# A change to a kernel

A Trainium2 kernel in Tile for eight cores. Each change is traced through the code before it is run; then its result is given, and at the end why.

## The inputs

From the reference program:

~~~python
kernel_name = 'mk_adj_preln_d2_adj_r2_e12f38'
~~~

The reference program's inputs, by name, type and shape, before any split over the cores:

~~~text
x: bfloat16 [10000, 128]
adj: bfloat16 [10000, 10000]
L0_gnn_item_feat: bfloat16 [10000, 128]
L0_gnn_W_item: bfloat16 [128, 128]
L0_gnn_b_item: bfloat16 [128]
L0_gnn_W_user: bfloat16 [128, 128]
L0_gnn_b_user: bfloat16 [128]
L1_gnn_gcn_w: bfloat16 [128, 128]
L1_gnn_gcn_b: bfloat16 [128]
L1_gnn_ln_g: bfloat16 [128]
L1_gnn_ln_b: bfloat16 [128]
L1_gnn_w_in: bfloat16 [128, 512]
L1_gnn_conv_w: bfloat16 [256, 4]
L1_gnn_conv_b: bfloat16 [256]
L1_gnn_w_xp: bfloat16 [256, 40]
L1_gnn_w_dt: bfloat16 [8, 256]
L1_gnn_b_dt: bfloat16 [256]
L1_gnn_A_log: bfloat16 [256, 16]
L1_gnn_D_skip: bfloat16 [256]
L1_gnn_w_out: bfloat16 [256, 128]
~~~

## The kernel

This version passes the check below. Lines that stand in the diff are not repeated here, as marked.

~~~python
import numpy as np
import concourse.bass as bass
from concourse import mybir
BF = mybir.dt.bfloat16
F32 = mybir.dt.float32
ACT = mybir.ActivationFunctionType
ALU = mybir.AluOpType
GROUPS = [list(range(8))]
# ... lines 9 to 25 stand in the diff
    slot = {}
    ld_end = []
    dma = t_dma
    for b in range(4):
        dma += LD
# ... lines 31 to 60 stand in the diff
                t = ld_end[nextb] + 2.0 if nextb < len(ld_end) else 1e9
                if rb == 0:
                    if len(free) >= 5:
                        t = max(t, sorted(free)[4][0])
                    else:
                        ok = False
                if ok:
                    cand.append((max(eng[e], t), 1, t, ("tr", c, rb)))
            if e == "PE":
                if nextp1 < NCH and ("tr", nextp1) in done:
                    t = max(done["tr", nextp1] + .2, h0)
                    cand.append((max(eng[e], t), 1, t, ("p1", nextp1)))
                for (i, m) in p2_left:
                    if ("p1", i) in done and ("H1", 2 * m) in done and ("H1", 2 * m + 1) in done:
                        t = max(done["H1", 2 * m], done["H1", 2 * m + 1], done["p1", i])
                        cand.append((max(eng[e], t), 2, (i, m), ("p2", i, m)))
            if cand:
                first = min(c[0] for c in cand)
                cand = [c for c in cand if c[0] <= first + 1e-9]
                cand.sort(key=lambda c: c[1])
                lo = [c for c in cand if c[1] == cand[0][1]]
                lo.sort(key=lambda c: c[2])
                pick = lo[0]
                if best is None or pick[0] < best[0]:
                    best = (pick[0], e, pick[3])
        t, e, job = best
# ... lines 87 to 95 stand in the diff
                free.sort()
                for m in range(5):
                    slot[c, m] = free.pop(0)[1]
            eng[e] = t + TR
            out.append((t, "tr", (c, rb)))
            nextb += 1
            if len(ld_end) < nb:
                dma = max(dma, eng[e]) + LD
                ld_end.append(dma)
            if rb == 3:
                done["tr", c] = eng[e]
        elif job[0] == "p1":
            c = job[1]
            eng[e] = t + P1
            out.append((t, "p1", c))
            done["p1", c] = eng[e]
            nextp1 += 1
            add(CH, 0, c, max(eng[e] + .2, done.get("h0T", 1e6)))
        else:
            i, m = job[1:]
            eng[e] = t + P2
            out.append((t, "p2", (i, m)))
            p2_left.remove((i, m))
            free.append((eng[e], slot[i, m]))
            p2_cnt[i] += 1
# ... lines 121 to 127 stand in the diff
    adj = ins["adj"]
    pid = nc.partition_id()
    rowbase = nc.snap(pid * W)
    haloexpr = nc.s_assert_within(nc.snap((pid > 0) * (pid * W - 3)), 0, 8747)
    ident_d = nc.inline_tensor(np.eye(128, dtype=np.float32), name="ident_c")
    mk = np.zeros((8, 128, 16), np.float32)
    for c in range(8):
        mk[c, :, 0:8] = (np.arange(8) < c).astype(np.float32)[None, :]
        mk[c, :, 8] = 1.0 if c > 0 else 0.0
    mask_d = nc.inline_tensor(mk, name="mask_c")
    keep_cm = tc.sbuf_pool(name="keep", bufs=1, side="left")
# ... lines 139 to 144 stand in the diff
    pm = pm_cm.__enter__()
    pa_cm = tc.psum_pool(name="pa", bufs=1, side="right", reuse_waits="tile")
    pa = pa_cm.__enter__()
    def misc(shape, dt, name):
        return pm.tile(shape, dt, name=name, tag="misc", bufs=3)
    def load(name, shape, ap, dt=BF, eng=None):
        t = keep.tile(shape, dt, name=name)
        (eng or nc.gpsimd).dma_start(t[:], ap)
        return t
    def chunked(t, src, eng):
        for two in range(2):
            sl = slice(64 * two, 64 * two + 64)
            eng.dma_start(t[sl, 0:9, :], src[0:1152, :].rearrange("(k m two) d -> two m k d", m=64, two=2)[two])
            eng.dma_start(t[sl, 9, :], src[1122:1250, :].rearrange("(m two) d -> two m d", two=2)[two])
    warm = keep.tile([128, 2], F32, name="warm")
    nc.vector.memset(warm[:, 0:1], 1.0)
    nc.scalar.activation(warm[:, 1:2], warm[:, 0:1], ACT.Abs_reciprocal_sqrt)
    identf = keep.tile([128, 128], F32, name="identf")
    nc.scalar.dma_start(identf[:], ident_d[:, :])
    item = stp.tile([128, NCH, 128], BF, name="item", tag="item")
    chunked(item, ins["L0_gnn_item_feat"], nc.sync)
    wi = load("wi", [128, 128], ins["L0_gnn_W_item"][:, :], eng=nc.scalar)
    bi = load("bi", [1, 128], ins["L0_gnn_b_item"][:].unsqueeze(0), eng=nc.scalar)
    xin = stp.tile([128, NCH, 128], BF, name="xin")
    wu = load("wu", [128, 128], ins["L0_gnn_W_user"][:, :], eng=nc.scalar)
    bu_b = load("bu_b", [128, 1], ins["L0_gnn_b_user"][:].rearrange("(p o) -> p o", o=1), eng=nc.scalar)
    bu = keep.tile([128, 1], F32, name="bu")
    nc.vector.tensor_copy(bu[:], bu_b[:])
    An = keep.tile([128, 2, 16], F32, name="An")
    def load_rows(raw, dst_r0, n, row):
        for a in range(4):
            nc.sync.dma_start(
                raw[32 * a + dst_r0: 32 * a + dst_r0 + n, :], adj[bass.ds(row, n), 2500 * a: 2500 * (a + 1)]
            )
    def load_block(c, rb):
        raw = stp.tile([128, 2500], BF, name="raw", tag="raw", bufs=4)
        r0 = START[c] + 32 * rb
        if c == 9 and rb == 0:
            load_rows(raw, 0, 3, haloexpr)
            load_rows(raw, 3, 29, rowbase + r0 + 3)
        else:
            load_rows(raw, 0, 32, rowbase + r0)
        return raw
    ident = keep.tile([128, 128], BF, name="ident")
    nc.vector.tensor_copy(ident[:], identf[:])
    ones = keep.tile([1, 512], BF, name="ones")
    nc.vector.memset(ones[:], 1.0)
    epst = keep.tile([128, 1], F32, name="epst")
    nc.vector.memset(epst[:], EPS)
    nhalf = keep.tile([128, 1], F32, name="nhalf")
    nc.vector.memset(nhalf[:], -0.5)
    T = tpool.tile([128, NSP, 8, 128, 2], BF, name="T")
    H1 = tpool.tile([128, NCH, 2, 4, 128], BF, name="H1")
    H0 = stp.tile([128, NCH, 2, 4, 128], BF, name="H0")
    mine0 = stp.tile([128, NCH, 128], BF, name="mine0", tag="mine")
    x1 = keep.tile([128, NCH, 128], F32, name="x1")
    hT = keep.tile([128, 3 + W], BF, name="hT")
    p2 = [pa.tile([128, 4, 128], F32, name="p2_%d" % i) for i in range(3)]
    for i in range(3):
        nc.vector.memset(p2[i][:], 0.0)
    def transposed(src, name):
        ps = misc([128, 128], BF, name + "p")
# ... lines 207 to 219 stand in the diff
    cc = coll_cm.__enter__()
    def send(dst, src, sem, pattern, **sizes):
        return cc.remote_dma_broadcast_einops(dst, src, remote_sem=sem, repeat=pattern, sizes=sizes or None)
    sched_cm = tc.manual_schedule(
        engines={mybir.EngineType.PE, mybir.EngineType.DVE, mybir.EngineType.Activation, mybir.EngineType.Pool}
    )
    sched_cm.__enter__()
    wiT = stp.tile([128, 128], BF, name="wiT")
    nc.vector.tensor_copy(wiT[:], transposed(wi[:], "wiT")[:])
    tot = 0
    for k0 in range(0, NCH, 4):
        n = min(4, NCH - k0)
        itp = misc([128, 4, 128], BF, "itp")
        itT = stp.tile([128, 4, 128], BF, name="itT", tag="itT", bufs=2)
        ps = misc([128, 4, 128], F32, "hps")
        for j in range(n):
            nc.tensor.transpose(itp[:, j, :], item[:, k0 + j, :], ident[:])
        nc.vector.tensor_copy(itT[:, 0:n, :], itp[:, 0:n, :])
        for j in range(n):
            nc.tensor.matmul(ps[:, j, :], itT[:, j, :], wiT[:], start=True, stop=False)
            nc.tensor.matmul(ps[:, j, :], ones[:, 0:128], bi[:], start=False, stop=True)
        nc.scalar.copy(mine0[:, k0:k0 + n, :], ps[:, 0:n, :])
        if k0 + n == NCH:
            nc.vector.memset(mine0[0:15, 9, :], 0.0)
            nc.vector.memset(mine0[64:79, 9, :], 0.0)
        for j in range(n):
            tot += send(H0[:, k0 + j].rearrange("p a b d -> p (a b) d"), mine0[:, k0 + j, :], cc.sems[NCH], "R (e q) d -> S (R q) e d", e=8, q=16)
    cc.wait_inc(cc.sems[NCH], tot, acquire=[H0[:]])
    mine1 = stp.tile([128, NCH, 128], BF, name="mine1", tag="mine")
    wuT = stp.tile([128, 128], BF, name="wuT")
    nc.vector.tensor_copy(wuT[:], transposed(wu[:], "wuT")[:])
    late = []
    defer = []
    def later(name, shape, ap):
        t = keep.tile(shape, BF, name=name)
        defer.append((t[:], ap))
        return t
    def f32col(name, ap2d, shape):
        raw = keep.tile(shape, BF, name=name + "_b")
        defer.append((raw[:], ap2d))
        t = keep.tile(shape, F32, name=name)
        late.append((t, raw))
        return t
    mask = keep.tile([128, 16], F32, name="mask")
    defer.append((mask[:], mask_d[bass.ds(pid, 1), :, :].rearrange("o p k -> (o p) k")))
    gw = later("gw", [128, 128], ins["L1_gnn_gcn_w"][:, :])
    gb = later("gb", [1, 128], ins["L1_gnn_gcn_b"][:].unsqueeze(0))
    lg = f32col("lg", ins["L1_gnn_ln_g"][:].rearrange("(p o) -> p o", o=1), [128, 1])
    lb = f32col("lb", ins["L1_gnn_ln_b"][:].rearrange("(p o) -> p o", o=1), [128, 1])
    cb = f32col("cb", ins["L1_gnn_conv_b"][:].rearrange("(s p) -> p s", p=128), [128, 2])
    bdt = f32col("bdt", ins["L1_gnn_b_dt"][:].rearrange("(s p) -> p s", p=128), [128, 2])
    Dk = f32col("Dk", ins["L1_gnn_D_skip"][:].rearrange("(s p) -> p s", p=128), [128, 2])
    Al = f32col("Al", ins["L1_gnn_A_log"][:, :].rearrange("(s p) n -> p s n", p=128), [128, 2, 16])
    w_in = later("w_in", [128, 512], ins["L1_gnn_w_in"][:, :])
    w_xp = later("w_xp", [128, 2, 40], ins["L1_gnn_w_xp"][:, :].rearrange("(s p) f -> p s f", p=128))
    w_dt = later("w_dt", [8, 256], ins["L1_gnn_w_dt"][:, :])
    w_out = later("w_out", [128, 2, 128], ins["L1_gnn_w_out"][:, :].rearrange("(s p) f -> p s f", p=128))
    cwb = stp.tile([128, 1024], BF, name="cwb")
    defer.append((cwb[:], ins["L1_gnn_conv_w"][:, :].rearrange("c k -> (c k)").unsqueeze(0).to_broadcast([128, 1024])))
    wk = keep.tile([128, 4, 256], BF, name="wk")
    lbm = keep.tile([128, 2], F32, name="lbm")
    diagD = keep.tile([128, 2, 128], BF, name="diagD")
    def late_constants():
        for t, raw in late:
            nc.gpsimd.tensor_copy(t[:], raw[:])
        for k in range(4):
            nc.gpsimd.tensor_tensor(
                wk[:, k, :], w_in[:, 0:256], cwb[:].rearrange("p (c k) -> p k c", k=4)[:, k, :], op=ALU.mult
            )
        nc.gpsimd.tensor_tensor(lbm[:, 0:1], lg[:], mask[:, 8:9], op=ALU.mult)
        nc.gpsimd.tensor_tensor(lbm[:, 1:2], lb[:], mask[:, 8:9], op=ALU.mult)
        for s in range(2):
# ... lines 292 to 298 stand in the diff
    nm0 = stp.tile([128, NCH], F32, name="nm0")
    h0 = stp.tile([128, NCH, 128], BF, name="h0", tag="item")
    h0T = stp.tile([128, NCH, 128], BF, name="h0T")
    def do_xs(_):
        for k in range(NCH):
            stats(xin[:, k, :], mv0[:, k, :])
    def do_xr(_):
        nc.scalar.activation(rs0[:], mv0[:, :, 1], ACT.Abs_reciprocal_sqrt, bias=epst[:], scale=1.0)
    def do_xn(_):
        nc.vector.scalar_tensor_tensor(nm0[:], mv0[:, :, 0], -1.0, rs0[:], op0=ALU.mult, op1=ALU.mult)
    def do_xa(_):
        for k in range(NCH):
            nc.scalar.activation(h0[:, k, :], xin[:, k, :], ACT.Relu, bias=nm0[:, k:k + 1], scale=rs0[:, k:k + 1])
    def do_xt(_):
        st["xt"] = []
        for k0 in range(0, NCH, 5):
            tp = misc([128, 5, 128], BF, "h0p")
            for k in range(5):
                nc.tensor.transpose(tp[:, k, :], h0[:, k0 + k, :], ident[:])
            st["xt"].append(tp)
    def do_xd(_):
        for i, tp in enumerate(st["xt"]):
            nc.scalar.copy(
# ... lines 322 to 327 stand in the diff
        raw = raws.pop(key)
        nxt = 4 * c + rb + 4
        rf = raw[:].bitcast(F32).rearrange("p (R x) -> p R x", R=2)
        for m, j0, nt, s in [(0, 0, 8, 0), (1, 0, 8, 128), (2, 0, 8, 256), (3, 0, 8, 384), (4, 0, 4, 512), (4, 4, 4, 561)]:
            o = T[:, slot[c, m]].bitcast(F32).rearrange("p t i r -> p t (i r)")
            nc.vector.transpose(
                o[:, j0:j0 + nt, 32 * rb:32 * (rb + 1)],
                rf[:, :, s:s + 16 * nt].rearrange("p R (t q) -> p t R q", q=16),
            )
        if nxt < 4 * NCH:
            raws[divmod(nxt, 4)] = load_block(*divmod(nxt, 4))
    def do_p1(c):
        p1 = pa.tile([128, 128], F32, name="p1", tag="p1", bufs=2)
        for jc in range(NCH):
            for t in range(4):
                for par in range(2):
                    nc.tensor.matmul(
                        p1[:], H0[:, jc, par, t, :], T[:, slot[c, jc // 2], (jc % 2) * 4 + t, :, par],
                        start=(jc == 0 and t == 0 and par == 0), stop=False,
                    )
        st["p1", c] = p1
    def do_relu(c):
        p1 = st.pop(("p1", c))
        nc.tensor.matmul(p1[:], wuT[:], h0T[:, c, :], start=False, stop=True)
        rT = stp.tile([128, 128], BF, name="rT", tag="rT", bufs=2)
        nc.scalar.activation(
            rT[:].rearrange("p (two m) -> p m two", two=2), p1[:].rearrange("p (m two) -> p m two", two=2),
            ACT.Relu, bias=bu[:], scale=1.0,
        )
        st["rT", c] = rT
    def do_xp(c):
        xp = misc([128, 128], F32, "xp")
        nc.tensor.matmul(xp[:], st.pop(("rT", c))[:], ident[:], start=True, stop=False)
# ... lines 361 to 367 stand in the diff
        st["r", c] = rstd(st["mv", c][:, 1:2], 1, "rs1")
    def do_xc(c):
        xc = stp.tile([128, 128], F32, name="xc", tag="xc", bufs=2)
        nc.vector.tensor_scalar(xc[:], st["xp", c][:], st["mv", c][:, 0:1], 0.0, op0=ALU.subtract, op1=ALU.max)
        if c == 9:
            nc.vector.memset(xc[0:15, :], 0.0)
            nc.vector.memset(xc[64:79, :], 0.0)
        st["xc", c] = xc
    def do_mn(c):
        nc.scalar.activation(mine1[:, c, :], st["xc", c][:], ACT.Copy, scale=st["r", c][:])
        inc = send(H1[:, c].rearrange("p a b d -> p (a b) d"), mine1[:, c, :], cc.sems[c], "R (e q) d -> S (R q) e d", e=8, q=16)
        cc.wait_inc(cc.sems[c], inc, acquire=[H1[:, c]])
        nc.scalar.copy(x1[:, c, :], st["xp", c][:])
    def do_p2(key):
        ic, m = key
        sl = slot[ic, m]
        dst = p2[ic % 3][:, ic // 3, :]
        for jt in range(8):
            for par in range(2):
                nc.tensor.matmul(
                    dst, H1[:, 2 * m + jt // 4, par, jt % 4, :], T[:, sl, jt, :, par],
# ... lines 389 to 395 stand in the diff
        g = misc([128, 128], F32, "g")
        nc.tensor.matmul(g[:], st["z2", ic][:], gw[:], start=True, stop=False)
# ... lines 398 to 414 stand in the diff
        st["tp", ic] = transposed(st["hn", ic][:], "hn")
    def do_ht(ic):
        tp = st["tp", ic]
        lo = 0
        if ic == 9:
# ... lines 420 to 426 stand in the diff
    chunked(xin, ins["x"], nc.sync)
    for (_, nm, key) in order:
        steps[nm](key)
        if (nm, key) == ("mn", 0):
            for dst, src in defer:
# ... lines 432 to 489 stand in the diff
                yp[:, s * W + t0:s * W + t0 + n], diagD[:, s, :], u[s][:, t0:t0 + n],
                start=(n > 286), stop=False, skip_group_check=True,
            )
    def accum(s, lhsT, src, stop):
        for (t0, n) in YT[s]:
            nc.tensor.matmul(
                yp[:, s * W + t0:s * W + t0 + n], lhsT, src[:, t0:t0 + n],
# ... lines 497 to 514 stand in the diff
                hm[:, s], sa[:, :, s * GN:(s + 1) * GN].rearrange("p k n -> p n k"),
                mask[:, 0:8].unsqueeze(1).to_broadcast([128, GN, 8]), op=ALU.mult,
            )
            nc.vector.tensor_tensor(
                Pm[:, s], Sm[:, s, :].unsqueeze(1).to_broadcast([128, GN, 8]),
                An[:, s, n0:n0 + GN].unsqueeze(2).to_broadcast([128, GN, 8]), op=ALU.mult,
            )
        nc.scalar.activation(Pm[:], Pm[:], ACT.Exp)
        nc.vector.memset(Pm[:, :, :, 0:1], 0.0)
        fl = "p s n k -> p (s n k)"
        nc.vector.tensor_tensor_scan(
            hin[:].rearrange(fl), Pm[:].rearrange(fl), hm[:].rearrange(fl), 0.0, op0=ALU.mult, op1=ALU.add
        )
# ... lines 528 to 564 stand in the diff
                waiting = None
        inc = send(st_all[g][:], st_out[:], cc.sems[g], "R p f -> S p R f")
        cc.wait_inc(cc.sems[g], inc, acquire=[st_all[g][:]])
        if waiting:
# ... lines 569 to 575 stand in the diff
    for c in range(NCH):
        o = mm()
        for two in range(2):
            for s in range(2):
                nc.tensor.matmul(
                    o[64 * two:64 * two + 64, 0:128],
# ... lines 582 to 588 stand in the diff
        cc.wait_inc(sem, inc, acquire=[fa[:, c]])
    for c in range(NCH):
        lo = 15 if c == 9 else 0
        dst = out[:, :].rearrange("(R w) d -> w R d", R=8)[START[c]:START[c] + 128].rearrange("(m two) R d -> two m R d", two=2)
        for two in range(2):
# ... lines 594 to 601 stand in the diff
~~~

## The check

Each version is built for the chip and then run in the instruction-level simulator with its race detector on. The run must end, and the outputs must be finite and agree with the reference within bounds. A version can fail by a data race, a semaphore race, a deadlock, NaN or inf, wrong values, a read of memory that it has not written, or a refusal by the build. The simulator fills memory that was never written with NaN and refuses most reads of bytes that still belong to an earlier tile. Tile gives a tile its slot at its first write; tiles of one tag take their slots in the order in which the code first writes them, while other ready work may be reordered; a deadlock over slots is found when the kernel is built.

## Change 1, to the kernel above

~~~diff
--- before.py
+++ after.py
@@ -9,17 +9,18 @@
 W = 1250
 NCH = 10
 START = [128 * k for k in range(9)] + [1122]
-NSP = 28
+NSP = 27
+UNITS = 4
 EPS = 1e-5
 PB = [(0, 448), (448, 448), (896, 354)]
 CARRY = [7, 6, 3]
 def input_shard_spec():
     c8 = ("core_a", "core_b", "hbm")
     return {"x": (c8, None), "L0_gnn_item_feat": (c8, None)}
-def plan(nsp, h0=27.0, t_dma=19.0, lat=4.5):
+def plan(nsp, units, h0=27.0, t_dma=19.0, lat=4.5):
     LD, TR, P1, P2 = 2.1, 1.78, 5.45, 1.07
     nb = 4 * NCH
-    eng = {"PE": 22.0, "DVE": 21.0, "ACT": 22.0}
+    eng = {"PE": 22.0, "DVE": 21.0, "ACT": 22.0, "POOL": 22.0}
     done = {}
     out = []
     free = [(0.0, i) for i in range(nsp)]
@@ -31,30 +32,69 @@
         ld_end.append(dma)
     p2_left = [(i, m) for i in range(NCH) for m in range(5)]
     p2_cnt = [0] * NCH
-    chains = {}
     nextb = 0
     nextp1 = 0
-    pend = {"PE": [], "DVE": [], "ACT": []}
-    CH = [("relu", "ACT", .3), ("xp", "PE", .2), ("st", "DVE", .3), ("rs", "ACT", .22), ("xc", "DVE", .27), ("mn", "ACT", .5)]
-    GC = [("z2", "ACT", .3), ("g", "PE", .2), ("rr", "ACT", .3), ("stg", "DVE", .3), ("rsg", "ACT", .22), ("hn", "DVE", .2),
-          ("tp", "PE", .1), ("ht", "ACT", .3)]
-    XL = [("xs", "DVE", 3.4), ("xr", "ACT", .22), ("xn", "DVE", .1), ("xa", "ACT", 4.0), ("xt", "PE", 1.2), ("xd", "ACT", 1.8)]
+    table = [None]
+    pend = {e: [] for e in eng}
+    CH = [("relu", "ACT", .3), ("xp", "PE", .2), ("st", "DVE", .3), ("rs", "POOL", .8), ("xc", "DVE", .27), ("mn", "ACT", .5)]
+    GC = [("z2", "ACT", .2), ("g", "PE", .2), ("rr", "ACT", .2), ("stg", "DVE", .35), ("rsg", "POOL", .8), ("hn", "DVE", .27),
+          ("tp", "PE", .1), ("ht", "DVE", .3)]
+    XL = [("xs", "DVE", 3.4), ("xr", "POOL", 1.0), ("xn", "DVE", .1), ("xa", "ACT", 4.0), ("xt", "PE", 1.2), ("xd", "ACT", 1.8)]
+    UC = [("cv", "PE", .95), ("u", "ACT", .52, "silu")]
+    ZC = [("zm", "PE", .25), ("sz", "ACT", .45, "silu")]
+    DB = [("dbm", "PE", .5), ("dbc", "DVE", .55)]
+    DTC = [("dtm", "PE", .25), ("dt", "ACT", .52, "sp"), ("v", "DVE", .55)]
+    MU = [("ma", "ACT", .95, "exp"), ("mb", "DVE", .55), ("ms", "DVE", 1.95), ("mh", "DVE", .55)]
+    blocks = [set(range(4)), set(range(7)), set(range(NCH))]
+    opened = set()
+    fin = {}
+    def tick(kind, key, need, t):
+        s = fin.setdefault(kind, {})
+        s[key] = t
+        return all(k in s for k in need)
     def add(seq, idx, key, t):
         if idx < len(seq):
-            nm, e, d = seq[idx]
+            nm, e, d = seq[idx][:3]
             pend[e].append((t, nm, d, seq, idx, key))
-        elif seq is CH:
+            return
+        if seq is CH:
             done["H1", key] = t + lat
         elif seq is XL:
             done["h0T"] = t
             pend["ACT"] = [(max(t, q[0]) if q[0] < 1e6 else t,) + q[1:] for q in pend["ACT"]]
+        elif seq is GC:
+            tick("gc", key, [], t)
+            for b, need in enumerate(blocks):
+                if b not in opened and need <= set(fin["gc"]):
+                    opened.add(b)
+                    for s in range(2):
+                        add(UC, 0, (b, s), t)
+        elif seq is UC:
+            b = key[0]
+            if tick("uc", key, [(b, 0), (b, 1)], t):
+                add(DB, 0, b, t)
+                for s in range(2):
+                    add(ZC, 0, (b, s), t)
+        elif seq is DB:
+            done["dbc", key] = t
+            for s in range(2):
+                add(DTC, 0, (key, s), t)
+        elif seq is DTC:
+            if key[0] < 2 and tick("dt", key, [(b, s) for b in range(2) for s in range(2)], t):
+                for k in range(units):
+                    add(MU, 0, k, max(t, done["dbc", 1] + 3.5))
     add(XL, 0, 0, t_dma + 4 * LD + 4.0)
     while p2_left or any(pend.values()) or nextp1 < NCH:
         best = None
-        for e in ("PE", "DVE", "ACT"):
+        for e in eng:
             cand = []
             for it in pend[e]:
-                cand.append((max(eng[e], it[0]), 0, it[0], ("p", it)))
+                late = 3 if it[3] is MU else 0
+                t = max(eng[e], it[0])
+                spec = it[3][it[4]]
+                if len(spec) > 3 and spec[3] != table[0]:
+                    t += 1.28
+                cand.append((t, late, (it[0], it[5] if late else 0), ("p", it)))
             if e == "DVE" and nextb < nb:
                 c, rb = divmod(nextb, 4)
                 ok = True
@@ -87,9 +127,12 @@
         if job[0] == "p":
             it = job[1]
             pend[e].remove(it)
+            spec = it[3][it[4]]
+            if len(spec) > 3:
+                table[0] = spec[3]
             eng[e] = t + it[2]
             out.append((t, it[1], it[5]))
-            add(it[3], it[4] + 1, it[5], eng[e] + .3)
+            add(it[3], it[4] + 1, it[5], eng[e] + (.1 if it[3] is MU and e == "DVE" else .3))
         elif job[0] == "tr":
             c, rb = job[1:]
             if rb == 0:
@@ -121,7 +164,10 @@
             if p2_cnt[i] == 5:
                 add(GC, 0, i, eng[e] + .2)
     out.sort(key=lambda o: o[0])
-    return out, slot
+    last = [slot[i, m] for i in (9, 8, 7) for m in range(5)]
+    last = list(dict.fromkeys(last + list(range(nsp))))
+    phys = {s: k for k, s in enumerate(last)}
+    return out, {k: phys[s] for k, s in slot.items()}
 def kernel(tc, ins, outs):
     nc = tc.nc
     out = outs[0]
@@ -139,6 +185,9 @@
     keep = keep_cm.__enter__()
     tp_cm = tc.sbuf_pool(name="tp", bufs=1, side="left", reuse_waits="tile")
     tpool = tp_cm.__enter__()
+    dr_cm = tc.tile_pool(name="dr", bufs=1, space=bass.MemoryType.DRAM)
+    dr = dr_cm.__enter__()
+    dbc_d = dr.tile([40, W], BF, name="dbc_d")
     st_cm = tc.sbuf_pool(name="st", bufs=1, side="right", reuse_waits="tile")
     stp = st_cm.__enter__()
     pm_cm = tc.psum_pool(name="pm", bufs=1, side="left")
@@ -207,13 +256,13 @@
         nc.tensor.transpose(ps[:], src, ident[:])
         return ps
     def rstd(mv, n, name):
-        r = stp.tile([128, n], F32, name=name, tag="rstd%d" % n, bufs=3)
-        ve = stp.tile([128, n], F32, name=name + "e", tag="rstde%d" % n, bufs=3)
+        r = keep.tile([128, n], F32, name=name, tag="rstd%d" % n, bufs=3)
+        ve = keep.tile([128, n], F32, name=name + "e", tag="rstde%d" % n, bufs=3)
         nc.gpsimd.tensor_scalar(ve[:], mv, EPS, None, op0=ALU.add)
         nc.gpsimd.tensor_tensor(r[:], ve[:], nhalf[:], op=ALU.pow)
         return r
     def stats(src, mv):
-        st = stp.tile([128, 6], F32, name="bst", tag="bst", bufs=4)
+        st = keep.tile([128, 6], F32, name="bst", tag="bst", bufs=4)
         nc.vector.bn_stats(st[:], src)
         nc.vector.bn_aggr(mv, st[:])
     coll_cm = tc.collective(replica_groups=GROUPS, shared_outs=[H0[:], H1[:]], sems=NCH + 1)
@@ -292,7 +341,7 @@
             nc.gpsimd.tensor_scalar(diagD[:, s, :], ident[:], Dk[:, s:s + 1], None, op0=ALU.mult)
         nc.scalar.activation(An[:], Al[:], ACT.Exp)
         nc.gpsimd.tensor_scalar(An[:], An[:], -1.0, None, op0=ALU.mult)
-    order, slot = plan(NSP)
+    order, slot = plan(NSP, UNITS)
     st = {}
     mv0 = stp.tile([128, NCH, 2], F32, name="mv0")
     rs0 = stp.tile([128, NCH], F32, name="rs0")
@@ -322,6 +371,105 @@
                 h0T[:, 5 * i:5 * i + 5, :].rearrange("p k (m two) -> p k two m", two=2),
                 tp[:].rearrange("p k (two m) -> p k two m", two=2),
             )
+    flat = T[:].rearrange("p s t i r -> p (s t i r)")
+    base = [15 * 2048]
+    def carve(count, n=W, dt_=BF):
+        res = []
+        for _ in range(count):
+            o = base[0]
+            if dt_ == F32:
+                o += o % 2
+                res.append(flat[:, o:o + 2 * n].bitcast(F32))
+                base[0] = o + 2 * n
+            else:
+                res.append(flat[:, o:o + n])
+                base[0] = o + n
+        assert base[0] <= NSP * 2048, base
+        return res
+    A_ = carve(2, W, F32)
+    B_ = carve(2)
+    Bb_ = carve(2)
+    Cb_ = carve(3)
+    H_ = carve(2)
+    E_ = carve(2)
+    HC_ = carve(4)
+    EC_ = [flat[:, k * W:(k + 1) * W] for k in range(24)]
+    W0 = PB[1][0] + PB[1][1]
+    def mm():
+        return misc([128, 512], F32, "mm")
+    def do_cv(key):
+        blk, s = key
+        t0, n = PB[blk]
+        q = mm()
+        for k in range(4):
+            nc.tensor.matmul(q[:, 0:n], wk[:, k, s * 128:(s + 1) * 128], hT[:, t0 + k:t0 + k + n], start=(k == 0), stop=(k == 3))
+        st["cv", key] = q
+    def do_u(key):
+        blk, s = key
+        t0, n = PB[blk]
+        nc.scalar.activation(u[s][:, t0:t0 + n], st.pop(("cv", key))[:, 0:n], ACT.Silu, bias=cb[:, s:s + 1], scale=1.0)
+    def do_zm(key):
+        blk, s = key
+        t0, n = PB[blk]
+        q = mm()
+        nc.tensor.matmul(q[:, 0:n], w_in[:, 256 + s * 128:256 + (s + 1) * 128], hT[:, 3 + t0:3 + t0 + n], start=True, stop=True)
+        st["zm", key] = q
+    def do_sz(key):
+        blk, s = key
+        t0, n = PB[blk]
+        nc.scalar.activation(sz[s][:, t0:t0 + n], st.pop(("zm", key))[:, 0:n], ACT.Silu)
+    def do_dbm(blk):
+        t0, n = PB[blk]
+        q = mm()
+        for s in range(2):
+            nc.tensor.matmul(q[0:40, 0:n], w_xp[:, s, :], u[s][:, t0:t0 + n], start=(s == 0), stop=(s == 1))
+        st["dbm", blk] = q
+    def do_dbc(blk):
+        t0, n = PB[blk]
+        nc.vector.tensor_copy(dbc[:, t0:t0 + n], st.pop(("dbm", blk))[0:40, 0:n])
+        nc.sync.dma_start(dbc_d[:, t0:t0 + n], dbc[:, t0:t0 + n])
+        if blk:
+            c0, c1 = (0, W0) if blk == 1 else (W0, W)
+            for n_ in range(UNITS // 2):
+                for dst, row in ((Bb_[n_], 8 + n_), (Cb_[n_], 24 + n_)):
+                    nc.sync.dma_start(dst[:, c0:c1], dbc_d[row:row + 1, c0:c1].to_broadcast([128, c1 - c0]))
+    def do_dtm(key):
+        blk, s = key
+        t0, n = PB[blk]
+        q = mm()
+        nc.tensor.matmul(q[:, 0:n], w_dt[:, s * 128:(s + 1) * 128], dbc[0:8, t0:t0 + n], start=True, stop=True)
+        st["dtm", key] = q
+    def do_dt(key):
+        blk, s = key
+        t0, n = PB[blk]
+        nc.scalar.activation(dt[s][:, t0:t0 + n], st.pop(("dtm", key))[:, 0:n], ACT.Softplus, bias=bdt[:, s:s + 1], scale=1.0)
+    def do_v(key):
+        blk, s = key
+        t0, n = PB[blk]
+        nc.vector.tensor_tensor(v[s][:, t0:t0 + n], dt[s][:, t0:t0 + n], u[s][:, t0:t0 + n], op=ALU.mult)
+    def unit_a(k, c0, c1):
+        n_, s = divmod(k, 2)
+        nc.scalar.activation(A_[k % 2][:, c0:c1], dt[s][:, c0:c1], ACT.Exp, scale=An[:, s, n_:n_ + 1])
+    def unit_b(k, c0, c1):
+        n_, s = divmod(k, 2)
+        nc.vector.tensor_tensor(B_[k % 2][:, c0:c1], v[s][:, c0:c1], Bb_[n_ % 2][:, c0:c1], op=ALU.mult)
+    def unit_h(k):
+        return (H_ + E_)[k] if k < UNITS else H_[k % 2]
+    def unit_s(k, c0, c1):
+        h = unit_h(k)
+        nc.vector.tensor_tensor_scan(
+            h[:, c0:c1], A_[k % 2][:, c0:c1], B_[k % 2][:, c0:c1], h[:, c0 - 1:c0] if c0 else 0.0, op0=ALU.mult, op1=ALU.add
+        )
+    def unit_hc(k, c0, c1):
+        nc.vector.tensor_tensor(HC_[k % 4][:, c0:c1], unit_h(k)[:, c0:c1], Cb_[(k // 2) % 3][:, c0:c1], op=ALU.mult)
+    def do_ma(k):
+        unit_a(k, 0, W0)
+    def do_mb(k):
+        unit_b(k, 0, W0)
+    def do_ms(k):
+        unit_s(k, 0, W0)
+    def do_mh(k):
+        unit_hc(k, 0, W0)
     raws = {}
     def do_tr(key):
         c, rb = key
@@ -361,7 +509,7 @@
         nc.tensor.matmul(xp[:], ident[:], xin[:, c, :], start=False, stop=True)
         st["xp", c] = xp
     def do_st(c):
-        mv = stp.tile([128, 2], F32, name="mv", tag="mv", bufs=4)
+        mv = keep.tile([128, 2], F32, name="mv", tag="mv", bufs=4)
         stats(st["xp", c][:], mv[:])
         st["mv", c] = mv
     def do_rs(c):
@@ -389,7 +537,7 @@
                     start=False, stop=(m == 4 and jt == 7 and par == 1), skip_group_check=True,
                 )
     def do_z2(ic):
-        z2 = stp.tile([128, 128], BF, name="z2", tag="z2", bufs=3)
+        z2 = keep.tile([128, 128], BF, name="z2", tag="z2", bufs=3)
         nc.scalar.copy(z2[:], p2[ic % 3][:, ic // 3, :])
         st["z2", ic] = z2
     def do_g(ic):
@@ -398,17 +546,17 @@
         nc.tensor.matmul(g[:], ones[:, 0:128], gb[:], start=False, stop=True)
         st["g", ic] = g
     def do_rr(ic):
-        rr = stp.tile([128, 128], F32, name="rr", tag="rr", bufs=3)
+        rr = keep.tile([128, 128], F32, name="rr", tag="rr", bufs=3)
         nc.scalar.activation(rr[:], st["g", ic][:], ACT.Relu)
         st["rr", ic] = rr
     def do_stg(ic):
-        mv = stp.tile([128, 2], F32, name="mvg", tag="mv", bufs=4)
+        mv = keep.tile([128, 2], F32, name="mvg", tag="mv", bufs=4)
         stats(st["rr", ic][:], mv[:])
         st["mvg", ic] = mv
     def do_rsg(ic):
         st["rg", ic] = rstd(st["mvg", ic][:, 1:2], 1, "rsg")
     def do_hn(ic):
-        hn = stp.tile([128, 128], BF, name="hn", tag="hn", bufs=3)
+        hn = keep.tile([128, 128], BF, name="hn", tag="hn", bufs=3)
         nc.vector.tensor_scalar(hn[:], st["rr", ic][:], st["mvg", ic][:, 0:1], st["rg", ic][:], op0=ALU.subtract, op1=ALU.mult)
         st["hn", ic] = hn
     def do_tp(ic):
@@ -420,7 +568,7 @@
             nc.vector.tensor_scalar(hT[:, 0:3], tp[:, 0:3], lbm[:, 0:1], lbm[:, 1:2], op0=ALU.mult, op1=ALU.add)
             lo = 30
         r0 = 3 + START[ic]
-        nc.scalar.activation(hT[:, r0 + lo:r0 + 128], tp[:, lo:128], ACT.Identity, bias=lb[:], scale=lg[:])
+        nc.vector.tensor_scalar(hT[:, r0 + lo:r0 + 128], tp[:, lo:128], lg[:], lb[:], op0=ALU.mult, op1=ALU.add)
     steps = {k[3:]: f for k, f in list(locals().items()) if k.startswith("do_")}
     for b in range(4):
         raws[divmod(b, 4)] = load_block(*divmod(b, 4))
@@ -432,58 +580,26 @@
                 nc.gpsimd.dma_start(dst, src)
         if (nm, key) == ("mn", 2):
             late_constants()
+        if (nm, key) == ("mn", 9):
+            st_cm.__exit__(None, None, None)
+            pr_cm = tc.sbuf_pool(name="pr", bufs=1, side="right", reuse_waits="tile")
+            pr = pr_cm.__enter__()
+            u = [pr.tile([128, W], BF, name="u%d" % s) for s in range(2)]
+            sz = [pr.tile([128, W], BF, name="sz%d" % s) for s in range(2)]
+            dt = [pr.tile([128, W], F32, name="dt%d" % s) for s in range(2)]
+            S = [pr.tile([128, W], F32, name="S%d" % s) for s in range(2)]
+            v = [pr.tile([128, W], BF, name="v%d" % s) for s in range(2)]
+            dbc = pr.tile([40, W], BF, name="dbc")
+            ecx = pr.tile([128, 6, W], BF, name="ecx")
+            st_all = [pr.tile([128, 8, 2 * g + 2], F32, name="st_all%d" % i) for i, g in enumerate(CARRY)]
     sched_cm.__exit__(None, None, None)
     coll_cm.__exit__(None, None, None)
     pa_cm.__exit__(None, None, None)
-    st_cm.__exit__(None, None, None)
-    tp_cm.__exit__(None, None, None)
-    pr_cm = tc.sbuf_pool(name="pr", bufs=1, side="right", reuse_waits="tile")
-    pr = pr_cm.__enter__()
-    sb_cm = tc.sbuf_pool(name="ph2", bufs=1, side="left", reuse_waits="tile")
-    sb = sb_cm.__enter__()
-    dr_cm = tc.tile_pool(name="dr", bufs=1, space=bass.MemoryType.DRAM)
-    dr = dr_cm.__enter__()
     ps_cm = tc.psum_pool(name="ps", bufs=1, side="right", reuse_waits="tile")
     ps_ = ps_cm.__enter__()
-    u = [pr.tile([128, W], BF, name="u%d" % s) for s in range(2)]
-    sz = [pr.tile([128, W], BF, name="sz%d" % s) for s in range(2)]
-    dt = [pr.tile([128, W], F32, name="dt%d" % s) for s in range(2)]
-    S = [pr.tile([128, W], F32, name="S%d" % s) for s in range(2)]
-    v = [pr.tile([128, W], BF, name="v%d" % s) for s in range(2)]
-    dbc = pr.tile([40, W], BF, name="dbc")
-    dbc_d = dr.tile([40, W], BF, name="dbc_d")
-    onesf = pr.tile([128, 448], BF, name="onesf")
-    nc.gpsimd.memset(onesf[:], 1.0)
     yp = ps_.tile([128, 2560], F32, name="yp")
     nc.vector.memset(yp[:, 1024:1536], 0.0)
     YT = [[(0, 512), (512, 512), (1024, 226)], [(0, 286), (286, 512), (798, 452)]]
-    def mm():
-        return misc([128, 512], F32, "mm")
-    for (t0, n) in PB:
-        for s in range(2):
-            q = mm()
-            for k in range(4):
-                nc.tensor.matmul(q[:, 0:n], wk[:, k, s * 128:(s + 1) * 128], hT[:, t0 + k:t0 + k + n], start=(k == 0), stop=(k == 3))
-            nc.scalar.activation(u[s][:, t0:t0 + n], q[:, 0:n], ACT.Silu, bias=cb[:, s:s + 1], scale=1.0)
-        q = mm()
-        for s in range(2):
-            nc.tensor.matmul(q[0:40, 0:n], w_xp[:, s, :], u[s][:, t0:t0 + n], start=(s == 0), stop=(s == 1))
-        nc.vector.tensor_copy(dbc[:, t0:t0 + n], q[0:40, 0:n])
-        nc.sync.dma_start(dbc_d[:, t0:t0 + n], dbc[:, t0:t0 + n])
-        for s in range(2):
-            q = mm()
-            nc.tensor.matmul(q[:, 0:n], w_in[:, 256 + s * 128:256 + (s + 1) * 128], hT[:, 3 + t0:3 + t0 + n], start=True, stop=True)
-            nc.scalar.activation(sz[s][:, t0:t0 + n], q[:, 0:n], ACT.Silu)
-        for s in range(2):
-            q = mm()
-            nc.tensor.matmul(q[:, 0:n], w_dt[:, s * 128:(s + 1) * 128], dbc[0:8, t0:t0 + n], start=True, stop=True)
-            nc.scalar.activation(dt[s][:, t0:t0 + n], q[:, 0:n], ACT.Softplus, bias=bdt[:, s:s + 1], scale=1.0)
-        for s in range(2):
-            nc.vector.tensor_tensor(v[s][:, t0:t0 + n], dt[s][:, t0:t0 + n], u[s][:, t0:t0 + n], op=ALU.mult)
-            nc.vector.tensor_tensor_scan(
-                S[s][:, t0:t0 + n], onesf[:, 0:n], dt[s][:, t0:t0 + n],
-                0.0 if t0 == 0 else S[s][:, t0 - 1:t0], op0=ALU.mult, op1=ALU.add,
-            )
     for s in range(2):
         for (t0, n) in YT[s]:
             nc.tensor.matmul(
@@ -497,18 +613,17 @@
                 start=False, stop=stop, skip_group_check=True,
             )
     EC = {}
-    st_all = [sb.tile([128, 8, 2 * g + 2], F32, name="st_all%d" % i) for i, g in enumerate(CARRY)]
-    fa = sb.tile([128, NCH, 8, 128], BF, name="fa")
+    fa = H1[:].rearrange("p c a b d -> p c (a b) d")
     coll_cm = tc.collective(
-        replica_groups=GROUPS, shared_outs=[t[:] for t in st_all] + [fa[:]], sems=len(CARRY) + NCH
+        replica_groups=GROUPS, shared_outs=[t[:] for t in st_all] + [H1[:]], sems=len(CARRY) + NCH
     )
     cc = coll_cm.__enter__()
     def carry(g, n0, GN):
         sa = st_all[g]
-        hm = sb.tile([128, 2, GN, 8], F32, name="hm%d" % g)
-        Pm = sb.tile([128, 2, GN, 8], F32, name="Pm%d" % g)
-        Sm = sb.tile([128, 2, 8], F32, name="Sm%d" % g)
-        hin = sb.tile([128, 2, GN, 8], F32, name="hin%d" % g)
+        hm = pr.tile([128, 2, GN, 8], F32, name="hm%d" % g)
+        Pm = pr.tile([128, 2, GN, 8], F32, name="Pm%d" % g)
+        Sm = pr.tile([128, 2, 8], F32, name="Sm%d" % g)
+        hin = pr.tile([128, 2, GN, 8], F32, name="hin%d" % g)
         for s in range(2):
             nc.vector.tensor_tensor(Sm[:, s, :], sa[:, :, 2 * GN + s], mask[:, 0:8], op=ALU.mult)
             nc.vector.tensor_tensor(
@@ -528,37 +643,49 @@
         for j in range(GN):
             n_ = n0 + j
             for s in range(2):
-                dg = sb.tile([128, 128], BF, name="dg", tag="dg", bufs=4)
+                dg = pr.tile([128, 128], BF, name="dg", tag="dg", bufs=4)
                 nc.vector.tensor_scalar(dg[:], ident[:], hin[:, s, j, 7:8], None, op0=ALU.mult)
                 accum(s, dg[:], EC[n_, s], n_ == 15)
+    def unit_e(k):
+        n_, s = divmod(k, 2)
+        e = E_[k % 2]
+        nc.scalar.activation(e, S[s][:], ACT.Exp, scale=An[:, s, n_:n_ + 1])
+        EC[n_, s] = EC_[k] if k < 24 else (ecx[:, k - 24] if k < 30 else u[k - 30][:])
+        nc.gpsimd.tensor_tensor(EC[n_, s], e, Cb_[n_ % 3], op=ALU.mult)
+    st_outs = [pr.tile([128, 2 * g + 2], F32, name="st_out%d" % i) for i, g in enumerate(CARRY)]
+    def unit_end(k, g, col):
+        nc.gpsimd.tensor_copy(st_outs[g][:, col:col + 1], unit_h(k)[:, W - 1:W])
+    for k in range(UNITS):
+        n_, s = divmod(k, 2)
+        unit_a(k, W0, W)
+        unit_b(k, W0, W)
+        unit_s(k, W0, W)
+        unit_hc(k, W0, W)
+        unit_end(k, 0, s * CARRY[0] + n_)
+        accum(s, ident[:], HC_[k % 4], False)
+    for s in range(2):
+        nc.vector.tensor_tensor_scan(S[s][:], dt[s][:], dt[s][:], 0.0, op0=ALU.add, op1=ALU.max)
+        for g, GN in enumerate(CARRY):
+            nc.vector.tensor_copy(st_outs[g][:, 2 * GN + s:2 * GN + s + 1], S[s][:, W - 1:W])
     waiting = None
     n_ = 0
     for g, GN in enumerate(CARRY):
         n0 = n_
-        st_out = sb.tile([128, 2 * GN + 2], F32, name="st_out%d" % g)
-        for s in range(2):
-            nc.vector.tensor_copy(st_out[:, 2 * GN + s:2 * GN + s + 1], S[s][:, W - 1:W])
+        st_out = st_outs[g]
         for j in range(GN):
-            Bb = sb.tile([128, W], BF, name="Bb", tag="Bb", bufs=2)
-            nc.sync.dma_start(Bb[:], dbc_d[8 + n_:9 + n_, :].to_broadcast([128, W]))
-            Cb = sb.tile([128, W], BF, name="Cb", tag="Cb", bufs=3)
-            nc.sync.dma_start(Cb[:], dbc_d[24 + n_:25 + n_, :].to_broadcast([128, W]))
+            if 2 * n_ >= UNITS:
+                nc.sync.dma_start(Bb_[n_ % 2], dbc_d[8 + n_:9 + n_, :].to_broadcast([128, W]))
+                nc.sync.dma_start(Cb_[n_ % 3], dbc_d[24 + n_:25 + n_, :].to_broadcast([128, W]))
             for s in range(2):
-                a = sb.tile([128, W], F32, name="a", tag="a", bufs=2)
-                nc.scalar.activation(a[:], dt[s][:], ACT.Exp, scale=An[:, s, n_:n_ + 1])
-                b = sb.tile([128, W], BF, name="b", tag="b", bufs=2)
-                nc.vector.tensor_tensor(b[:], v[s][:], Bb[:], op=ALU.mult)
-                h = sb.tile([128, W], BF, name="h", tag="h", bufs=2)
-                nc.vector.tensor_tensor_scan(h[:], a[:], b[:], 0.0, op0=ALU.mult, op1=ALU.add)
-                nc.gpsimd.tensor_copy(st_out[:, s * GN + j:s * GN + j + 1], h[:, W - 1:W])
-                hc = sb.tile([128, W], BF, name="hc", tag="hc", bufs=3)
-                nc.vector.tensor_tensor(hc[:], h[:], Cb[:], op=ALU.mult)
-                accum(s, ident[:], hc, False)
-                e = sb.tile([128, W], BF, name="e", tag="e", bufs=2)
-                nc.scalar.activation(e[:], S[s][:], ACT.Exp, scale=An[:, s, n_:n_ + 1])
-                ec = sb.tile([128, W], BF, name="ec", tag="ec%d_%d" % (n_, s), bufs=1)
-                nc.gpsimd.tensor_tensor(ec[:], e[:], Cb[:], op=ALU.mult)
-                EC[n_, s] = ec
+                k = 2 * n_ + s
+                if k >= UNITS:
+                    unit_a(k, 0, W)
+                    unit_b(k, 0, W)
+                    unit_s(k, 0, W)
+                    unit_hc(k, 0, W)
+                    unit_end(k, g, s * GN + j)
+                    accum(s, ident[:], HC_[k % 4], False)
+                unit_e(k)
             n_ += 1
             if waiting and j == 2:
                 carry(*waiting)
@@ -569,7 +696,7 @@
             carry(*waiting)
         waiting = (g, n0, GN)
     carry(*waiting)
-    ysb = [sb.tile([128, W], BF, name="ysb%d" % s, tag="ec0_%d" % s) for s in range(2)]
+    ysb = [B_[0], B_[1]]
     for s in range(2):
         for (t0, n) in YT[s]:
             nc.vector.tensor_tensor(ysb[s][:, t0:t0 + n], yp[:, s * W + t0:s * W + t0 + n], sz[s][:, t0:t0 + n], op=ALU.mult)
@@ -582,7 +709,7 @@
                     ysb[s][:, START[c]:START[c] + 128].rearrange("p (m two) -> p two m", two=2)[:, two, :],
                     w_out[:, s, :], start=(s == 0), stop=(s == 1),
                 )
-        fo = sb.tile([128, 128], BF, name="fo%d" % c)
+        fo = pr.tile([128, 128], BF, name="fo%d" % c, tag="fo", bufs=4)
         nc.vector.tensor_tensor(fo[:], o[:, 0:128], x1[:, c, :], op=ALU.add)
         sem = cc.sems[len(CARRY) + c]
         inc = send(fa[:, c], fo[:], sem, "R p f -> S p R f")
@@ -594,8 +721,8 @@
             nc.sync.dma_start(dst[two, lo:64], fa[64 * two + lo:64 * two + 64, c])
     coll_cm.__exit__(None, None, None)
     ps_cm.__exit__(None, None, None)
+    pr_cm.__exit__(None, None, None)
     dr_cm.__exit__(None, None, None)
-    sb_cm.__exit__(None, None, None)
-    pr_cm.__exit__(None, None, None)
     pm_cm.__exit__(None, None, None)
+    tp_cm.__exit__(None, None, None)
     keep_cm.__exit__(None, None, None)
~~~

### Trace

1. Hunks in order.
 - Constants and plan: NSP 28 to 27, UNITS 4, a POOL queue, revised CH/GC/XL, new chains UC, ZC, DB, DTC, MU, `blocks`, activation-table penalties.
 - Plan return: slots renumbered so chunks 9, 8, 7 hold the lowest T slots.
 - Pools: DRAM tile `dbc_d` created early.
 - `rstd`, `stats`, mv, z2, rr, hn tiles move from stp to keep.
 - `flat`/`carve`: A_, B_, Bb_, Cb_, H_, E_, HC_, EC_ are views of T; new do_cv to do_mh steps, of which do_cv to do_dt use misc PSUM tiles.
 - do_ht: the main write moves from ACT to DVE.
 - At ("mn", 9): st pool exits, pr pool opens with u, sz, dt, S, v, dbc, ecx, st_all.
 - Old projection block removed; S is now one scan per half; `fa` is a view of H1; unit tails, EC storage, ysb, fo and pool exits change.

2. Carving. One T slot is 8*128*2 = 2048 elements. The base is 15*2048 = 30720. The carves take A_ 5000, B_ 2500, Bb_ 2500, Cb_ 3750, H_ 2500, E_ 2500, HC_ 5000, or 23750 in all. The end is 54470, and `assert base[0] <= NSP * 2048` allows 55296. EC_ ends at 24*1250 = 30000, below 30720. No overlap.

3. Do carved bytes still hold adjacency data when units start? `last` gives chunks 9, 8, 7 at most 15 distinct slots, numbered 0 to 14. Slots from 15 up hold only chunks 0 to 6 or nothing. The first carved writes are the Bb_/Cb_ DMAs in do_dbc(1). That step follows UC for block 1, opened by `need <= set(fin["gc"])` with need = range(7). A chunk enters gc after `p2_cnt[i] == 5`, so its reads of T precede in program order. Closed.

4. Names and pool lifetime. Is u touched before its creation at ("mn", 9)? Every gc needs p2 (i, 4), which needs `("H1", 2 * m + 1) in done`, namely H1 9, set after mn 9. So every UC step comes later, and the closures find u. The stp users relu, xp, xc and raw are finished by then. Steps that continue (z2, rr, mv, rstd, hn) are now in keep. Closed for use after release.

5. Space, in bytes per partition. T is 27*4096 = 110592 and H1 20480. Keep comes to about 16384 plus 3520 for the moved tiles. Left side: about 150976. The right side has about 212,800 - 150976, or about 61,800. Total 59488. The older st pool is about 57184. Both fit, with about 2.3 KB spare. PSUM: misc 3 banks, p2 3, p1 2; later yp takes 5 of 5. Fits.

6. Which hT columns does each early block read? do_cv runs `hT[:, t0 + k:t0 + k + n]` for k = 0..3.
 - Block 0, t0 = 0, n = 448: k = 0 reads columns 0..447, k = 3 reads 3..450.
 - Block 1, t0 = 448: columns 448..898.
 - Block 2, t0 = 896, n = 354: columns 896..1252.
 The writes are in do_ht: `r0 = 3 + START[ic]` and `hT[:, r0 + lo:r0 + 128]`. Chunk 0 writes 3..130, chunk 3 writes 387..514, chunk 6 writes 771..898. Blocks 0 and 1 therefore have their ordinary columns from chunks 0..3 and 0..6.

7. Who writes columns 0..2? The only such line is `nc.vector.tensor_scalar(hT[:, 0:3], tp[:, 0:3], lbm[:, 0:1], lbm[:, 1:2], ...)`, under `if ic == 9:`. The halo rows come with chunk 9, from load_rows at `haloexpr`. The gate is `blocks = [set(range(4)), set(range(7)), set(range(NCH))]`; block 0 does not list 9.

8. Could chunk 9 nevertheless finish before chunk 3? All p2 (i, 4) become ready together once H1 9 lands, since every p1 precedes mn 9. The sort uses `c[2]`, which is (i, m), so (0, 4), (1, 4), (2, 4), (3, 4) come before (9, 4). Each costs 1.07, so chunk 9 ends its p2 at least about 6.4 after chunk 3. A GC chain is about 4.7 long and first come, first served. When ht(3) ends, UC block 0 is queued at priority 0, ahead of remaining p2 work at priority 2 with an equal start. So cv (0, 0) and cv (0, 1) are emitted before ht(9). In program order the matmuls read hT[:, 0:3] first; the later write is merely a write after a read, and no dependency brings it forward. The removed code did the projection after the whole order loop, hence after ht(9).

9. What do those bytes hold? hT is a keep tile with no earlier owner of its bytes and no memset in the printed lines. They are unwritten and filled with NaN. In cv(0, s) the k = 0 matmul covers output columns 0..2 with NaN, k = 1 columns 0..1, k = 2 column 0. u[s][:, 0:3] becomes NaN. From there dbc, dt and v carry NaN, and `tensor_tensor_scan` carries it along time from column 0. Every core is hit, since the mask in lbm acts only in the late write.

10. Misc slots. Around block 0, cv (0,0), cv (0,1), a tp and a g may want four tiles of three. u waits 1.28 for a table while rr goes ahead on ACT. The tp tile is released by ht on DVE, independently of u, so a slot appears to cycle. A cycle with dtm tiles waiting for the softplus table is similarly relieved by u on the silu table. The plan does not model misc slots, so a build deadlock remains possible but is not established.

11. Remaining places. S: max(dt + state, dt) equals the running sum for softplus values, which are not negative. Unit tails seed from `h[:, c0 - 1:c0]`, column 895, written by ms. `(H_ + E_)[k]` keeps h of units 2 and 3 in E_, read by unit_hc and unit_end before unit_e rewrites it. EC for k = 30, 31 overwrites u after diagD and v have used it. The H1 view `fa` has matching shape [128, 10, 8, 128]; p2 reads precede the second collective, which lists `H1[:]` among its shared_outs. No further certain fault.

12. Weighing. The halo read of hT[:, 0:3] before ht(9) follows from the plan's own gate. The bytes belong to no earlier tile, so a refusal over stale ownership is not expected; the matmul gives NaN instead. A slot deadlock at build would come first but is only possible. The forecast is NaN on the way, with classification as an unwritten read the nearest alternative.

Verdict before the run: it produces NaN or inf (chance of passing: 4 in 100).

### Result

The version read memory that it had not written, or went out of bounds.

~~~text
concourse.bass_interp.WorkerFailure: Worker process crashed during simulation: 1 (exit code 1), 2 (exit code 1), 3 (exit code 1), 4 (exit code 1), 5 (exit code 1), 6 (exit code 1), 7 (exit code 1), 8 (exit code 1)
Worker 1 raised RuntimeError: Attempt to read data for sbuf tensor hT_219 (id: 25) accessed memory that's partially uninitialized
(The other workers' errors are in this exception's `raised`, and on stderr.)
~~~

## Trying a fix

Steps 7 and 8 found it: tensor `hT_219` is `hT`, and its partially uninitialized bytes fit columns 0..2, read by `cv` of block 0 before `ht` of chunk 9. All eight workers fail alike. Blocks 0 and 1 must both wait for chunk 9, because `dbc(1)` also broadcasts block 0's columns.

~~~diff
--- before.py
+++ after.py
@@ -46,5 +46,5 @@
     DTC = [("dtm", "PE", .25), ("dt", "ACT", .52, "sp"), ("v", "DVE", .55)]
     MU = [("ma", "ACT", .95, "exp"), ("mb", "DVE", .55), ("ms", "DVE", 1.95), ("mh", "DVE", .55)]
-    blocks = [set(range(4)), set(range(7)), set(range(NCH))]
+    blocks = [set(range(4)) | {9}, set(range(7)) | {9}, set(range(NCH))]
     opened = set()
     fin = {}
~~~

No `cv` is now planned before chunk 9's `ht`, so all of `hT[:, 0:451]` is written for block 0. Chunk 9 normally finishes last, so the three blocks open together; ties keep block 0 first, and `dbc(0)` precedes `dbc(1)`. Space is unchanged. Three misc slots see six `cv` steps, but no GC steps compete and each reader depends on earlier matmuls only. The main risk is a later fault in the tails or the second collective. Chance of passing: 66 in 100.

The patched version gave wrong values.

~~~text
AssertionError: relative error 9.886910e-02 > 2e-2
assert 0.09886910260244214 < 0.02
~~~

### A second try, on top of the first

The first fault is gone: every read passes, and a hidden one shows as relative error 0.0989. The plan queues all four MU chains together, though `A_[k % 2]` and `B_[k % 2]` have two buffers. With the first exp at 0, ACT plans `ma` at 0, 0.95, 1.9, 2.85. DVE plans `ms(0)` at 1.9 to 3.85, `mb(1)` to 4.4, `mb(2)` to 4.95, `mh(0)` to 5.5, `mb(3)` to 6.05, and only then `ms(1)`. Emission follows those times, so unit 1 scans units 3's A and B without any race. `ma(2)` also ties with `ms(0)`. With two buffer pairs, a repair must place `ma(k + 2)` after `ms(k)`; four buffer pairs do not fit the 826 spare elements. Starting unit k + 2 when unit k's `mh` ends covers both rings.

~~~diff
--- before.py
+++ after.py
@@ -82,6 +82,9 @@
         elif seq is DTC:
             if key[0] < 2 and tick("dt", key, [(b, s) for b in range(2) for s in range(2)], t):
-                for k in range(units):
+                for k in range(min(units, 2)):
                     add(MU, 0, k, max(t, done["dbc", 1] + 3.5))
+        elif seq is MU:
+            if key + 2 < units:
+                add(MU, 0, key + 2, t)
     add(XL, 0, 0, t_dma + 4 * LD + 4.0)
     while p2_left or any(pend.values()) or nextp1 < NCH:
~~~

`mh(0)` now precedes `ma(2)` and `mh(1)` precedes `ma(3)`, so each scan reads its own unit's A and B. The outer loop still drains all four chains, and the later tails run unit by unit. The patch adds no tile, byte or PSUM slot. Left are the bf16 scan seed at column 895, which rounds slightly, and any further value fault in the carry or the shared H1 view; none stands out in the printed lines. Chance of passing: 86 in 100.

The patched version passed the check.

The second run bears out the reused A and B buffers, as only the start of the later units changed; its pass, after the read fault had vanished in the first try, shows both faults cured (the patched version was not run on a chip). Given up is the early opening of blocks 0 and 1. Waiting for `mh` is more than the buffers need, since `ms` reads them last; ranking chunk 9 first among the p2 candidates might win overlap back. "All eight workers fail alike" says too much: all eight crashed, but only worker 1's error is printed.

## Why change 1 failed

Two rules decide the case. The simulator refuses a matmul's read of bytes never written, and no dependency can move a write that the program issues later in front of that read. Before the change the write of `hT[:, 0:3]` in do_ht was the same, but all projections ran after the order loop, which protected columns 0..2.

The second rule is that Tile orders conflicting accesses by the order in which the code issues them. Where a plan emits an overwrite of a shared buffer before the last read of the old contents, the reader waits properly and gets the wrong unit's data, with no race to report. Before the change, `a` and `b` were fresh tiles for each unit in a plain loop, emitted one unit after another, so each scan preceded the next use of its slot.

On a chip (not run) the code's own order would feed leftover SBUF bytes into the first convolution columns, so the values would be harmed too.

The trace in hindsight. Steps 6 to 8 decided the first fault, and they hold. The cause is right, but the form was not. Steps 9 and 12 are false where they say what the read leads to: "the k = 0 matmul covers output columns 0..2 with NaN", with the NaN that step 9 then follows into u, dbc, dt and v, and "the matmul gives NaN instead"; the read itself was refused, so no NaN followed. Step 11's "No further certain fault" passed over a real one: it checked the tails and the h buffers but not the order in which the plan emits units that share `A_[k % 2]` and `B_[k % 2]`. The runs show it: wrong values once the first fault was gone, and a pass in the patched version. Step 10's slot-deadlock doubt is settled for the failing version: its build completed.

To carry over. When consumers are moved into a planned order with per-block gates, list every column each block reads, halo columns included, and check that the gate contains the chunk that writes each; also check that units sharing a rotating buffer cannot be planned before the last read of it.
